# A change to a kernel

A Trainium2 kernel in Tile for eight cores. Each change is traced through the code before it is run; then its result is given, and at the end why.

## The inputs

From the reference program:

~~~python
kernel_name = 'mk_conv_attn_hybrid_d2_conv_nchw256_r2_6672eb'
~~~

The reference program's inputs, by name, type and shape, before any split over the cores:

~~~text
x: bfloat16 [8, 128, 32, 32]
L0_conv_Wq: bfloat16 [64, 128]
L0_conv_bq: bfloat16 [64]
L0_conv_Wk: bfloat16 [64, 128]
L0_conv_bk: bfloat16 [64]
L0_conv_Wv: bfloat16 [64, 128]
L0_conv_bv: bfloat16 [64]
L0_conv_Wo: bfloat16 [128, 64]
L0_conv_bo: bfloat16 [128]
L1_attn_W_in: bfloat16 [584, 128]
L1_attn_conv_w: bfloat16 [320, 4]
L1_attn_conv_b: bfloat16 [320]
L1_attn_dt_bias: bfloat16 [8]
L1_attn_A_log: bfloat16 [8]
L1_attn_Dp: bfloat16 [8]
L1_attn_gnorm_w: bfloat16 [256]
L1_attn_norm_w: bfloat16 [128]
L1_attn_W_out: bfloat16 [128, 256]
L1_ffn_router_w: bfloat16 [8, 128]
L1_ffn_w1: bfloat16 [8, 128, 128]
L1_ffn_b1: bfloat16 [8, 128]
L1_ffn_w2: bfloat16 [8, 128, 128]
L1_ffn_b2: bfloat16 [8, 128]
~~~

## The kernel

This version passes the check below. Lines that stand in the diff are not repeated here, as marked.

~~~python
import concourse.bass as bass
from concourse import mybir
AF = mybir.ActivationFunctionType
OP = mybir.AluOpType
BF = mybir.dt.bfloat16
F32 = mybir.dt.float32
EPS32 = 1.1920928955078125e-07
def input_shard_spec():
    return {"x": (("core_a", "core_b", "hbm"), None, None, None)}
def kernel(tc, ins, outs):
    nc = tc.nc
    V, A, G, P, SY = nc.vector, nc.scalar, nc.gpsimd, nc.tensor, nc.sync
    ins = {n: v[tuple(slice(None) for _ in v.shape)] for n, v in ins.items()}
    out = outs[0][tuple(slice(None) for _ in outs[0].shape)]
    from contextlib import ExitStack
    with ExitStack() as es:
        cp = es.enter_context(tc.sbuf_pool(name="const", bufs=1))
        wp = es.enter_context(tc.sbuf_pool(name="work", bufs=2))
        pp = es.enter_context(tc.psum_pool(name="ps", bufs=2))
        def ct(shape, dt, name):
            return cp.tile(shape, dt, name=name)
        def wt(shape, dt, name, bufs=2):
# ... lines 23 to 38 stand in the diff
        SY.dma_start(out=wo2[:], in_=ins["L0_conv_Wo"])
        bo = ct([128, 1], BF, "bo")
        SY.dma_start(out=bo[:], in_=ins["L0_conv_bo"].unsqueeze(1))
        win = ct([128, 5, 128], BF, "win")
        SY.dma_start(out=win[:, 0:4, :], in_=ins["L1_attn_W_in"][0:512].rearrange("(k p) d -> p k d", p=128))
# ... lines 44 to 57 stand in the diff
        SY.dma_start(out=wout[:], in_=ins["L1_attn_W_out"])
        rw8 = ct([8, 128], BF, "rw8")
        SY.dma_start(out=rw8[:], in_=ins["L1_ffn_router_w"])
        b18 = ct([8, 128], BF, "b18")
        SY.dma_start(out=b18[:], in_=ins["L1_ffn_b1"])
# ... lines 63 to 125 stand in the diff
        gs = ct([128, 2], F32, "gs")
        V.bn_aggr(out=gs[:], in_=st[:].rearrange("p a b -> p (a b)"))
        V.scalar_tensor_tensor(out=gs[:, 1:2], in0=gs[:, 0:1], scalar=gs[:, 0:1], in1=gs[:, 1:2],
                               op0=OP.mult, op1=OP.add)
        gps = ps([128, 2], F32, "sm")
        P.matmul(gps[:], lhsT=g4[:], rhs=gs[:], start=True, stop=True)
        gm = ct([128, 2], F32, "gm")
        V.tensor_copy(out=gm[:], in_=gps[:])
        gv = ct([128, 1], F32, "gv")
        V.scalar_tensor_tensor(out=gv[:], in0=gm[:, 0:1], scalar=gm[:, 0:1], in1=gm[:, 1:2],
                               op0=OP.mult, op1=OP.subtract)
# ... lines 137 to 145 stand in the diff
            V.tensor_scalar(out=xg[:, sl], in0=x_sb[:, sl], scalar1=gm[:, 0:1], scalar2=gr[:],
                            op0=OP.subtract, op1=OP.mult)
        wps = ps([128, 3, 64], BF, "sm")
        for i in range(3):
# ... lines 150 to 167 stand in the diff
            P.matmul(kp[:], lhsT=wT[:, 1, :], rhs=xg[:, 512 * h:512 * h + 512], start=True, stop=True)
            A.activation(out=k[0:64, 512 * h:512 * h + 512], in_=kp[:], func=AF.Identity, bias=bqk[:, 1:2])
            qp = ps([64, 512], F32, "s")
            P.matmul(qp[:], lhsT=wT[:, 0, :], rhs=xgp[:, 8 * h:8 * h + 8, :], start=True, stop=True)
            V.tensor_scalar(out=q[0:64, 512 * h:512 * h + 512], in0=qp[:], scalar1=bqk[:, 0:1], scalar2=None, op0=OP.add)
        vp = ps([128, 8, 64], F32, "acc")
# ... lines 174 to 179 stand in the diff
        wp1 = ps([128, 4, 128], BF, "sm")
        for i in range(4):
            P.transpose(wp1[:, i, :], win[:, i, :], I[:])
        A.activation(out=winT[:, 0:512], in_=wp1[:].rearrange("p a b -> p (a b)"), func=AF.Copy, scale=normf[:])
        wp2 = ps([128, 72], BF, "sm")
        P.transpose(wp2[:], win[0:72, 4, :], I[0:72, 0:72])
        A.activation(out=winT[:, 512:584], in_=wp2[:], func=AF.Copy, scale=normf[:])
        wz = ct([128, 256], BF, "wz")
        wx = ct([128, 320], BF, "wx")
        wdt = ct([128, 8], BF, "wdt")
        cps = ps([128, 512], F32, "s")
        P.matmul(cps[:], lhsT=C[:], rhs=winT[:, 0:512], start=True, stop=True)
        A.copy(out=wz[:], in_=cps[:, 0:256])
        A.copy(out=wx[:, 0:256], in_=cps[:, 256:512])
        cps2 = ps([128, 72], F32, "s")
        P.matmul(cps2[:], lhsT=C[:], rhs=winT[:, 512:584], start=True, stop=True)
        A.copy(out=wx[:, 256:320], in_=cps2[:, 0:64])
        A.copy(out=wdt[:], in_=cps2[:, 64:72])
        wk = ct([128, 4, 320], BF, "wk")
        for i in range(4):
            G.tensor_tensor(out=wk[:, i, :], in0=wx[:], in1=cw_bc[:, :, i], op=OP.mult)
        w1c = ct([128, 8, 128], BF, "w1c")
        for h in range(2):
            c1p = ps([128, 512], F32, "s")
            P.matmul(c1p[:], lhsT=C[:], rhs=w1[:, 4 * h:4 * h + 4, :], start=True, stop=True)
            A.copy(out=w1c[:, 4 * h:4 * h + 4, :], in_=c1p[:].rearrange("p (a b) -> p a b", a=4))
        rbp = ps([128, 16], BF, "sm")
        P.transpose(rbp[:, 0:8], rw8[:], I[0:8, 0:8])
        P.transpose(rbp[:, 8:16], b18[:], I[0:8, 0:8])
        rb = ct([128, 8], BF, "rb")
        V.tensor_copy(out=rb[:], in_=rbp[:, 0:8])
        b1T = ct([128, 8], F32, "b1T")
        V.tensor_copy(out=b1T[:], in_=rbp[:, 8:16])
        rcp = ps([128, 8], F32, "sm")
        P.matmul(rcp[:], lhsT=C[:], rhs=rb[:], start=True, stop=True)
        rwc = ct([128, 8], BF, "rwc")
        V.tensor_copy(out=rwc[:], in_=rcp[:])
        gnf = ct([128, 2], F32, "gnf")
        V.tensor_copy(out=gnf[:], in_=gnw[:])
        woutT = ct([128, 2, 128], BF, "woutT")
        wtp = ps([128, 2, 128], BF, "sm")
        for i in range(2):
            P.transpose(wtp[:, i, :], wout[:, 128 * i:128 * i + 128], I[:])
            V.tensor_scalar(out=woutT[:, i, :], in0=wtp[:, i, :], scalar1=gnf[:, i:i + 1], scalar2=None, op0=OP.mult)
# ... lines 224 to 274 stand in the diff
                P.matmul(sp[:, 0, i:i + 1], lhsT=src[:, 128 * i:128 * i + 128], rhs=ocol[:], start=True, stop=True)
                P.matmul(sp[:, 1, i:i + 1], lhsT=sq[:, 128 * i:128 * i + 128], rhs=ocol[:], start=True, stop=True)
            ms = wt([128, 2, 4], F32, "ms")
            V.tensor_copy(out=ms[:], in_=sp[:])
            m2 = wt([128, 4], F32, "m2")
            V.tensor_tensor(out=m2[:], in0=ms[:, 0, :], in1=ms[:, 0, :], op=OP.mult)
            var = wt([128, 4], F32, "var")
            V.tensor_tensor(out=var[:], in0=ms[:, 1, :], in1=m2[:], op=OP.subtract)
            return var
        def ln1(h):
            csl = slice(512 * h, 512 * h + 512)
            sq = wt([128, 512], BF, "sq")
            V.tensor_tensor(out=sq[:], in0=x1b[:, csl], in1=x1b[:, csl], op=OP.mult)
            var = ln_stats(x1b[:, csl], sq)
            a12 = wt([128, 2, 4], F32, "a12")
            V.tensor_scalar(out=var[:], in0=var[:], scalar1=0.0, scalar2=None, op0=OP.max)
# ... lines 291 to 299 stand in the diff
                    P.transpose(rp[:, w, 128 * i:128 * i + 128], r12[:, w, i:i + 1].to_broadcast([128, 128]), I[:])
            V.tensor_tensor(out=xs2[:, 4 + 512 * h:4 + 512 * h + 512], in0=x1b[:, csl], in1=rp[:, 1, :], op=OP.mult)
            V.tensor_tensor(out=xs1[:, csl], in0=x1b[:, csl], in1=rp[:, 0, :], op=OP.mult)
        def dtpath(h):
            dp = ps([128, 4, 8], F32, "sm")
            for i in range(4):
                t0 = 4 + 512 * h + 128 * i
                P.matmul(dp[:, i, :], lhsT=xs2[:, t0:t0 + 128], rhs=wdt[:], start=True, stop=True)
            u = wt([128, 4, 8], F32, "u")
            V.tensor_tensor(out=u[:], in0=dp[:], in1=s8f[:, 0, :].unsqueeze(1).to_broadcast([128, 4, 8]), op=OP.add)
# ... lines 310 to 317 stand in the diff
            V.tensor_tensor(out=a[:], in0=dt[:], in1=Abc[:].unsqueeze(1).to_broadcast([128, 4, 8]), op=OP.mult)
            ep = ps([128, 48], F32, "sm")
            P.matmul(ep[:, 0:32], lhsT=LE[:], rhs=a[:], start=True, stop=True)
            for c in range(2):
                for g in range(4):
# ... lines 323 to 342 stand in the diff
                T = 4 * h + i
                pa = ps([128, 320], F32, "s")
                P.matmul(pa[:], lhsT=orow[:], rhs=cb[:], start=True, stop=False)
# ... lines 346 to 352 stand in the diff
                    P.transpose(bcp[32 * g:32 * g + 32, 1, 128 * i:128 * i + 128], xB[:, 288:320], I[:])
# ... lines 354 to 360 stand in the diff
            V.tensor_copy(out=bct[:, 1, :], in_=bcp[:, 1, :])
            C4 = wt([128, 4, 512], BF, "C4")
            for g in range(4):
                V.tensor_scalar(out=C4[:, g, :], in0=bct[:, 1, :], scalar1=mG[:, g:g + 1], scalar2=None, op0=OP.mult)
            gp = ps([128, 4, 64], F32, "sm")
            for i in range(4):
                for c in range(2):
                    t0 = 128 * i + 64 * c
# ... lines 369 to 374 stand in the diff
                T = 4 * h + i
                xB, E = xBs[i], Es[i]
                xv = xB[:, 0:256].rearrange("p (h q) -> p h q", h=8)
                xdt = wt([128, 8, 32], BF, "xdt", 3)
# ... lines 379 to 386 stand in the diff
                for c in range(2):
                    hs = slice(64 * c, 64 * c + 64)
                    V.tensor_tensor(out=m2[hs, :, hs], in0=E[hs, :, :], in1=Gm[hs, i, :].unsqueeze(1).to_broadcast([64, 8, 64]), op=OP.mult)
# ... lines 390 to 396 stand in the diff
                        V.scalar_tensor_tensor(out=Sall[:, n + 1, hh, :], in0=Sall[:, n, hh, :],
                                               scalar=ec[:, 32 + 8 * c + 2 * i + hh:33 + 8 * c + 2 * i + hh],
                                               in1=lp[:, c, hh, :], op0=OP.mult, op1=OP.add)
                ip = ps([128, 4, 64], F32, "s")
                for c in range(2):
                    t0 = 128 * i + 64 * c
                    for g in range(4):
                        P.matmul(ip[64 * c:64 * c + 64, g, :], lhsT=C4[:, g, t0:t0 + 64],
                                 rhs=Sall[:, 2 * T + c, :, :].rearrange("p a b -> p (a b)"), start=True, stop=True)
                t1 = wt([128, 8, 32], BF, "t1", 3)
                V.tensor_tensor(out=t1[:], in0=ip[:].rearrange("p g (a b) -> p (g a) b", a=2),
                                in1=ec[:, 8 * i:8 * i + 8].unsqueeze(2).to_broadcast([128, 8, 32]), op=OP.mult)
                yp = ps([128, 8, 32], F32, "acc")
                P.matmul(yp[:], lhsT=I[:], rhs=dx[:], start=True, stop=False, skip_group_check=True)
                for hd in range(8):
                    P.matmul(yp[:, hd, :], lhsT=m2[:, hd, :], rhs=xdt[:, hd, :], start=False, stop=False, skip_group_check=True)
                P.matmul(yp[:], lhsT=I[:], rhs=t1[:], start=False, stop=True, skip_group_check=True)
                V.tensor_tensor(out=gg[:, i, :], in0=yp[:].rearrange("p a b -> p (a b)"), in1=szs[i][:], op=OP.mult)
                junk = wt([128, 256], BF, "junk")
                A.activation(out=junk[:], in_=gg[:, i, :], func=AF.Square, accum_out=ss[:, i:i + 1])
            V.tensor_scalar(out=ss[:], in0=ss[:], scalar1=1.0 / 256, scalar2=1e-5, op0=OP.mult, op1=OP.add)
            rr = wt([128, 4], F32, "rr")
            G.tensor_tensor(out=rr[:], in0=ss[:], in1=mhalf[:, 0:4], op=OP.pow)
            gtp = ps([128, 2, 512], BF, "acc")
            for i in range(4):
                V.tensor_scalar(out=gg[:, i, :], in0=gg[:, i, :], scalar1=rr[:, i:i + 1], scalar2=None, op0=OP.mult)
                for e in range(2):
                    P.transpose(gtp[:, e, 128 * i:128 * i + 128], gg[:, i, 128 * e:128 * e + 128], I[:])
            gT = wt([128, 2, 512], BF, "gT")
            V.tensor_copy(out=gT[:], in_=gtp[:])
            csl = slice(512 * h, 512 * h + 512)
            tp = ps([128, 512], F32, "acc")
            P.matmul(tp[:], lhsT=I[:], rhs=x1b[:, csl], start=True, stop=False)
            P.matmul(tp[:], lhsT=C[:], rhs=xs1[:, csl], start=False, stop=False)
            for e in range(2):
                P.matmul(tp[:], lhsT=woutT[:, e, :], rhs=gT[:, e, :], start=False, stop=(e == 1))
            t2 = wt([128, 512], BF, "t2")
            A.copy(out=t2[:], in_=tp[:])
            return t2
        def moe(h, t2):
            sq = wt([128, 512], BF, "sq")
            V.tensor_tensor(out=sq[:], in0=t2[:], in1=t2[:], op=OP.mult)
            var = ln_stats(t2, sq)
            V.tensor_scalar(out=var[:], in0=var[:], scalar1=0.0, scalar2=1e-5, op0=OP.max, op1=OP.add)
            r = wt([128, 4], BF, "r")
            G.tensor_tensor(out=r[:], in0=var[:], in1=mhalf[:, 0:4], op=OP.pow)
            rp = ps([128, 512], BF, "sm")
            for i in range(4):
                P.transpose(rp[:, 128 * i:128 * i + 128], r[:, i:i + 1].to_broadcast([128, 128]), I[:])
            ts = wt([128, 512], BF, "ts")
            V.tensor_tensor(out=ts[:], in0=t2[:], in1=rp[:], op=OP.mult)
            lp = ps([128, 4, 8], F32, "sm")
            for i in range(4):
                P.matmul(lp[:, i, :], lhsT=ts[:, 128 * i:128 * i + 128], rhs=rwc[:], start=True, stop=True)
            lg = wt([128, 4, 8], F32, "lg")
            V.tensor_copy(out=lg[:], in_=lp[:])
            m8 = wt([128, 4, 8], F32, "m8")
            for i in range(4):
                V.max(out=m8[:, i, :], in_=lg[:, i, :])
# ... lines 456 to 462 stand in the diff
            V.tensor_tensor(out=e1[:], in0=lg[:], in1=m8[:, :, 0:1].to_broadcast([128, 4, 8]), op=OP.is_equal)
            V.tensor_tensor(out=e1[:], in0=e1[:], in1=th[:].unsqueeze(2).to_broadcast([128, 4, 8]), op=OP.mult)
            e2 = wt([128, 4, 8], F32, "e2")
            V.tensor_tensor(out=e2[:], in0=lg[:], in1=m8[:, :, 1:2].to_broadcast([128, 4, 8]), op=OP.is_ge)
            V.tensor_tensor(out=e2[:], in0=e2[:], in1=c2[:].unsqueeze(2).to_broadcast([128, 4, 8]), op=OP.mult)
            cc = wt([128, 4, 8], BF, "cc")
            V.tensor_tensor(out=cc[:], in0=e2[:], in1=e1[:], op=OP.subtract)
            ctp = ps([8, 512], BF, "sm")
            for i in range(4):
                P.transpose(ctp[:, 128 * i:128 * i + 128], cc[:, i, :], I[:])
            cT = wt([8, 512], BF, "cT")
            V.tensor_copy(out=cT[:], in_=ctp[:])
            fp = ps([128, 512], F32, "acc")
            P.matmul(fp[:], lhsT=I[:], rhs=t2[:], start=True, stop=False)
            P.matmul(fp[:], lhsT=C[:], rhs=ts[:], start=False, stop=False)
            P.matmul(fp[:], lhsT=b2[:], rhs=cT[:], start=False, stop=False)
            for e in range(8):
# ... lines 480 to 486 stand in the diff
                hc = wt([128, 512], BF, "hc", 3)
                V.tensor_tensor(out=hc[:], in0=he[:], in1=bp[:], op=OP.mult)
# ... lines 489 to 502 stand in the diff
            incs = []
            for h in range(2):
                incs.append(cc.remote_dma_broadcast_einops(every[h][:], outb[:, 512 * h:512 * h + 512], remote_sem=cc.sems[h],
                                                           repeat="R p f -> S p R f"))
            for h in range(2):
                cc.wait_inc(cc.sems[h], incs[h], acquire=[every[h][:]])
        ov = out.rearrange("b c h w -> c b (h w)")
        for h in range(2):
            SY.dma_start(out=ov[:, :, 512 * h:512 * h + 512], in_=every[h][:])
~~~

## The check

Each version is built for the chip and then run in the instruction-level simulator with its race detector on. The run must end, and the outputs must be finite and agree with the reference within bounds. A version can fail by a data race, a semaphore race, a deadlock, NaN or inf, wrong values, a read of memory that it has not written, or a refusal by the build. The simulator fills memory that was never written with NaN and refuses most reads of bytes that still belong to an earlier tile. Tile gives a tile its slot at its first write; tiles of one tag take their slots in the order in which the code first writes them, while other ready work may be reordered; a deadlock over slots is found when the kernel is built.

## Change 1, to the kernel above

~~~diff
--- before.py
+++ after.py
@@ -23,16 +23,38 @@
             return wp.tile(shape, dt, name=name, bufs=bufs)
         def ps(shape, dt, tag):
             return pp.tile(shape, dt, name=tag, tag=tag, bufs={"s": 4, "acc": 2, "sm": 2}[tag])
+        phases = []
+        def act(ph, inst):
+            while len(phases) <= ph:
+                phases.append([])
+            if ph > 0:
+                for o in phases[ph - 1]:
+                    tc.add_manual_dep(inst.ins, o.ins.name, mybir.DependencyInfo(
+                        mybir.DependencyClass.NoSync, mybir.DependencyReason.DATA), reason="table order")
+            phases[ph].append(inst)
+        A.preload_act_table_set("natural_log_exp_and_others")
+        I = ct([128, 128], BF, "I")
+        G.memset(I[:], 0.0)
+        G.affine_select(out=I[:], in_=I[:], compare_op=OP.not_equal, fill=1.0, base=0,
+                        pattern=[[-1, 128]], channel_multiplier=1)
+        g4 = ct([128, 128], F32, "g4")
+        G.memset(g4[:], 0.25)
+        g4v = g4[:].rearrange("p (g r) -> p g r", r=4)
+        G.affine_select(out=g4v, in_=g4v, compare_op=OP.is_ge, fill=0.0, base=0,
+                        pattern=[[-4, 32], [0, 4]], channel_multiplier=1)
+        G.affine_select(out=g4v, in_=g4v, compare_op=OP.is_ge, fill=0.0, base=3,
+                        pattern=[[4, 32], [0, 4]], channel_multiplier=-1)
         x_sb = ct([128, 1024], BF, "x_sb")
         xin = ins["x"].rearrange("b c h w -> (b c) (h w)")
         SY.dma_start(out=x_sb[:, 0:512], in_=xin[:, 0:512])
         A.dma_start(out=x_sb[:, 512:1024], in_=xin[:, 512:1024])
         wqkv = ct([64, 3, 128], BF, "wqkv")
-        for i, n in enumerate(("L0_conv_Wq", "L0_conv_Wk", "L0_conv_Wv")):
-            SY.dma_start(out=wqkv[:, i, :], in_=ins[n])
+        SY.dma_start(out=wqkv[:, 0, :], in_=ins["L0_conv_Wq"])
+        A.dma_start(out=wqkv[:, 1, :], in_=ins["L0_conv_Wk"])
         bqk = ct([64, 2], BF, "bqk")
         SY.dma_start(out=bqk[:, 0:1], in_=ins["L0_conv_bq"].unsqueeze(1))
-        SY.dma_start(out=bqk[:, 1:2], in_=ins["L0_conv_bk"].unsqueeze(1))
+        A.dma_start(out=bqk[:, 1:2], in_=ins["L0_conv_bk"].unsqueeze(1))
+        SY.dma_start(out=wqkv[:, 2, :], in_=ins["L0_conv_Wv"])
         bv_bc = ct([128, 64], BF, "bv_bc")
         SY.dma_start(out=bv_bc[:], in_=ins["L0_conv_bv"].partition_broadcast(128))
         wo2 = ct([128, 64], BF, "wo2")
@@ -44,14 +66,14 @@
         SY.dma_start(out=win[0:72, 4, :], in_=ins["L1_attn_W_in"][512:584])
         normw = ct([128, 1], BF, "normw")
         SY.dma_start(out=normw[:], in_=ins["L1_attn_norm_w"].unsqueeze(1))
-        cw_bc = ct([128, 320, 4], BF, "cw_bc")
-        G.dma_start(out=cw_bc[:].rearrange("p a b -> p (a b)"),
-                    in_=ins["L1_attn_conv_w"].rearrange("a b -> (a b)").partition_broadcast(128))
-        cb = ct([1, 320], BF, "cb")
-        SY.dma_start(out=cb[:], in_=ins["L1_attn_conv_b"].unsqueeze(0))
         s8 = ct([128, 3, 8], BF, "s8")
         for i, n in enumerate(("L1_attn_dt_bias", "L1_attn_A_log", "L1_attn_Dp")):
             SY.dma_start(out=s8[:, i, :], in_=ins[n].partition_broadcast(128))
+        cw_bc = ct([128, 320, 4], BF, "cw_bc")
+        SY.dma_start(out=cw_bc[:].rearrange("p a b -> p (a b)"),
+                     in_=ins["L1_attn_conv_w"].rearrange("a b -> (a b)").partition_broadcast(128))
+        cb = ct([1, 320], BF, "cb")
+        SY.dma_start(out=cb[:], in_=ins["L1_attn_conv_b"].unsqueeze(0))
         gnw = ct([128, 2], BF, "gnw")
         SY.dma_start(out=gnw[:], in_=ins["L1_attn_gnorm_w"].rearrange("(k p) -> p k", p=128))
         wout = ct([128, 256], BF, "wout")
@@ -63,63 +85,58 @@
         b2 = ct([8, 128], BF, "b2")
         SY.dma_start(out=b2[:], in_=ins["L1_ffn_b2"])
         w1 = ct([128, 8, 128], BF, "w1")
-        G.dma_start(out=w1[:], in_=ins["L1_ffn_w1"].rearrange("e d f -> d e f"))
+        SY.dma_start(out=w1[:], in_=ins["L1_ffn_w1"].rearrange("e d f -> d e f"))
         w2 = ct([128, 8, 128], BF, "w2")
-        G.dma_start(out=w2[:], in_=ins["L1_ffn_w2"].rearrange("e f d -> f e d"))
-        I = ct([128, 128], BF, "I")
-        G.memset(I[:], 0.0)
-        G.affine_select(out=I[:], in_=I[:], compare_op=OP.not_equal, fill=1.0, base=0,
-                        pattern=[[-1, 128]], channel_multiplier=1)
+        SY.dma_start(out=w2[:], in_=ins["L1_ffn_w2"].rearrange("e f d -> f e d"))
+        q = ct([128, 1024], BF, "q")
+        k = ct([128, 1024], BF, "k")
+        G.memset(q[64:128, :], 0.0)
+        G.memset(k[64:128, :], 0.0)
+        G.memset(k[64:65, :], 1.0)
         nI = ct([128, 128], BF, "nI")
         V.tensor_scalar(out=nI[:], in0=I[:], scalar1=-1.0, scalar2=None, op0=OP.mult)
         C = ct([128, 128], BF, "C")
         V.tensor_scalar(out=C[:], in0=I[:], scalar1=-1.0 / 128, scalar2=None, op0=OP.add)
-        g4 = ct([128, 128], F32, "g4")
-        G.memset(g4[:], 0.25)
-        g4v = g4[:].rearrange("p (g r) -> p g r", r=4)
-        G.affine_select(out=g4v, in_=g4v, compare_op=OP.is_ge, fill=0.0, base=0,
-                        pattern=[[-4, 32], [0, 4]], channel_multiplier=1)
-        G.affine_select(out=g4v, in_=g4v, compare_op=OP.is_ge, fill=0.0, base=3,
-                        pattern=[[4, 32], [0, 4]], channel_multiplier=-1)
-        SU = ct([128, 128], BF, "SU")
-        G.memset(SU[:], 1.0)
-        G.affine_select(out=SU[:], in_=SU[:], compare_op=OP.is_gt, fill=0.0, base=0,
-                        pattern=[[-1, 128]], channel_multiplier=1)
-        V.memset(SU[64:128, 0:64], 0.0)
-        LE = ct([128, 128], BF, "LE")
-        G.memset(LE[:], 1.0)
-        G.affine_select(out=LE[:], in_=LE[:], compare_op=OP.is_ge, fill=0.0, base=0,
-                        pattern=[[1, 128]], channel_multiplier=-1)
-        V.memset(LE[0:64, 64:128], 0.0)
-        LT = ct([128, 64], BF, "LT")
-        V.tensor_copy(out=LT[0:64, :], in_=LE[0:64, 0:64])
-        V.tensor_copy(out=LT[64:128, :], in_=LE[64:128, 64:128])
-        mAB = ct([128, 2], F32, "mAB")
-        V.memset(mAB[:], 0.0)
-        V.memset(mAB[0:64, 0:1], 1.0)
-        V.memset(mAB[64:128, 1:2], 1.0)
-        onesAB = ct([128, 2, 32], BF, "onesAB")
-        V.memset(onesAB[:], 0.0)
-        V.memset(onesAB[0:64, 0, :], 1.0)
-        V.memset(onesAB[64:128, 1, :], 1.0)
-        mG = ct([128, 4], F32, "mG")
-        V.memset(mG[:], 0.0)
-        for g in range(4):
-            V.memset(mG[32 * g:32 * g + 32, g:g + 1], 1.0)
-        ocol = ct([128, 1], BF, "ocol")
-        V.memset(ocol[:], 1.0 / 128)
-        orow = ct([1, 128], BF, "orow")
-        V.memset(orow[:], 1.0)
-        mhalf = ct([128, 8], F32, "mhalf")
-        V.memset(mhalf[:], -0.5)
-        M2 = [ct([128, 8, 128], BF, f"M2_{i}") for i in range(3)]
-        for m in M2:
-            G.memset(m[:], 0.0)
-        def eps_tile(v, n):
-            t = ct([128, 1], F32, n)
-            V.memset(t[:], v)
-            return t
-        one_t = eps_tile(1.0, "one_t")
+        woT = ct([128, 2, 128], BF, "woT")
+        G.memset(woT[:], 0.0)
+        va = ct([128, 8, 65], BF, "va")
+        G.memset(va[:, :, 64:65], 1.0)
+        def consts():
+            SU = ct([128, 128], BF, "SU")
+            G.memset(SU[:], 1.0)
+            G.affine_select(out=SU[:], in_=SU[:], compare_op=OP.is_gt, fill=0.0, base=0,
+                            pattern=[[-1, 128]], channel_multiplier=1)
+            G.memset(SU[64:128, 0:64], 0.0)
+            LE = ct([128, 128], BF, "LE")
+            G.memset(LE[:], 1.0)
+            G.affine_select(out=LE[:], in_=LE[:], compare_op=OP.is_ge, fill=0.0, base=0,
+                            pattern=[[1, 128]], channel_multiplier=-1)
+            G.memset(LE[0:64, 64:128], 0.0)
+            LT = ct([128, 64], BF, "LT")
+            G.tensor_copy(out=LT[0:64, :], in_=LE[0:64, 0:64])
+            G.tensor_copy(out=LT[64:128, :], in_=LE[64:128, 64:128])
+            LTx = ct([128, 64, 8], BF, "LTx")
+            G.tensor_copy(out=LTx[:], in_=LT[:].unsqueeze(2).to_broadcast([128, 64, 8]))
+            onesAB = ct([128, 2, 32], BF, "onesAB")
+            G.memset(onesAB[:], 0.0)
+            G.memset(onesAB[0:64, 0, :], 1.0)
+            G.memset(onesAB[64:128, 1, :], 1.0)
+            mG = ct([128, 4], F32, "mG")
+            G.memset(mG[:], 0.0)
+            for g in range(4):
+                G.memset(mG[32 * g:32 * g + 32, g:g + 1], 1.0)
+            ocol = ct([128, 1], BF, "ocol")
+            G.memset(ocol[:], 1.0 / 128)
+            orow = ct([1, 128], BF, "orow")
+            G.memset(orow[:], 1.0)
+            mhalf = ct([128, 8], F32, "mhalf")
+            G.memset(mhalf[:], -0.5)
+            one_t = ct([128, 1], F32, "one_t")
+            G.memset(one_t[:], 1.0)
+            M2 = [ct([128, 8, 128], BF, f"M2_{i}") for i in range(3)]
+            for m in M2:
+                G.memset(m[:], 0.0)
+            return SU, LE, LT, LTx, onesAB, mG, ocol, orow, mhalf, one_t, M2
         st = ct([128, 2, 6], F32, "st")
         for h in range(2):
             V.bn_stats(out=st[:, h, :], in_=x_sb[:, 512 * h:512 * h + 512])
@@ -137,9 +154,9 @@
         V.tensor_scalar(out=gv[:], in0=gv[:], scalar1=-1.0, scalar2=0.0, op0=OP.mult, op1=OP.max)
         V.tensor_scalar(out=gv[:], in0=gv[:], scalar1=1e-5, scalar2=None, op0=OP.add)
         gl = ct([128, 1], F32, "gl")
-        A.activation(out=gl[:], in_=gv[:], func=AF.Ln)
+        act(0, A.activation(out=gl[:], in_=gv[:], func=AF.Ln))
         gr = ct([128, 1], F32, "gr")
-        A.activation(out=gr[:], in_=gl[:], func=AF.Exp, scale=-0.5)
+        act(0, A.activation(out=gr[:], in_=gl[:], func=AF.Exp, scale=-0.5))
         xg = ct([128, 1024], BF, "xg")
         for h in range(2):
             sl = slice(512 * h, 512 * h + 512)
@@ -150,18 +167,11 @@
             P.transpose(wps[:, i, :], wqkv[:, i, :], I[0:64, 0:64])
         wT = ct([128, 3, 64], BF, "wT")
         V.tensor_copy(out=wT[:], in_=wps[:])
-        woT = ct([128, 2, 128], BF, "woT")
-        V.memset(woT[:], 0.0)
         wops = ps([128, 128], BF, "sm")
         P.transpose(wops[0:64, :], wo2[:], I[:])
         P.transpose(wops[64:128, :], wo2[:], I[:])
         V.tensor_copy(out=woT[0:64, 0, :], in_=wops[0:64, :])
         V.tensor_copy(out=woT[64:128, 1, :], in_=wops[64:128, :])
-        q = ct([65, 1024], BF, "q")
-        k = ct([65, 1024], BF, "k")
-        V.memset(k[64:65, :], 1.0)
-        va = ct([128, 8, 65], BF, "va")
-        V.memset(va[:, :, 64:65], 1.0)
         xgp = xg[:].rearrange("p (c j) -> p j c", j=16)
         for h in range(2):
             kp = ps([64, 512], F32, "s")
@@ -174,6 +184,56 @@
         for m in range(8):
             P.matmul(vp[:, m, :], lhsT=xg[:, 128 * m:128 * m + 128], rhs=wT[:, 2, :], start=True, stop=True)
         V.tensor_tensor(out=va[:, :, 0:64], in0=vp[:], in1=bv_bc[:].unsqueeze(1).to_broadcast([128, 8, 64]), op=OP.add)
+        x1b = ct([128, 1024], BF, "x1b")
+        xs2 = ct([128, 4 + 1024], BF, "xs2")
+        V.memset(xs2[:, 0:4], 0.0)
+        xs1 = ct([128, 1024], BF, "xs1")
+        Sall = ct([128, 17, 2, 32], BF, "Sall")
+        V.memset(Sall[:, 0, :, :], 0.0)
+        every = [ct([128, 8, 512], BF, f"every{h}") for h in range(2)]
+        outb = ct([128, 1024], BF, "outb")
+        ops = {}
+        def attention(t):
+            h, i = t // 4, t % 4
+            csl = slice(512 * h, 512 * h + 512)
+            n0 = 128 * t
+            if i == 0:
+                ops[h] = ps([128, 4, 65], F32, "acc")
+            op = ops[h]
+            mx = wt([128, 2], F32, "mx", 3)
+            for mh in range(2):
+                sp = ps([128, 512], F32, "s")
+                P.matmul(sp[:], lhsT=q[:, n0:n0 + 128], rhs=k[:, 512 * mh:512 * mh + 512], start=True, stop=True)
+                V.tensor_reduce(out=mx[:, mh:mh + 1], in_=sp[:], axis=mybir.AxisListType.X, op=OP.max)
+            mxb = wt([128, 1], BF, "mxb", 3)
+            V.tensor_tensor(out=mxb[:], in0=mx[:, 0:1], in1=mx[:, 1:2], op=OP.max)
+            mp = ps([128, 128], F32, "sm")
+            P.matmul(mp[64:65, :], lhsT=mxb[:], rhs=nI[:], start=True, stop=True)
+            A.copy(out=q[64:65, n0:n0 + 128], in_=mp[64:65, :])
+            for mh in range(2):
+                sp = ps([128, 4, 128], F32, "s")
+                for m in range(4):
+                    mm = 4 * mh + m
+                    P.matmul(sp[:, m, :], lhsT=k[:, 128 * mm:128 * mm + 128], rhs=q[:, n0:n0 + 128], start=True, stop=True)
+                pt = wt([128, 4, 128], BF, "pt", 4)
+                act(0, A.activation(out=pt[:], in_=sp[:], func=AF.Exp, scale=0.125))
+                for m in range(4):
+                    P.matmul(op[:, i, :], lhsT=pt[:, m, :], rhs=va[:, 4 * mh + m, :],
+                             start=(mh == 0 and m == 0), stop=(mh == 1 and m == 3), skip_group_check=True)
+            if i < 3:
+                return
+            rc = wt([128, 4], F32, "rc")
+            V.reciprocal(out=rc[:], in_=op[:, :, 64])
+            on = wt([128, 4, 64], BF, "on")
+            V.tensor_tensor(out=on[:], in0=op[:, :, 0:64], in1=rc[:].unsqueeze(2).to_broadcast([128, 4, 64]), op=OP.mult)
+            yp = ps([128, 4, 2, 64], F32, "acc")
+            for jj in range(2):
+                P.matmul(yp[:, :, jj, :], lhsT=woT[:, jj, :], rhs=on[:], start=True, stop=True)
+            V.scalar_tensor_tensor(out=x1b[:, csl], in0=yp[:].rearrange("p a b c -> p (a b c)"), scalar=bo[:], in1=x_sb[:, csl],
+                                   op0=OP.add, op1=OP.add)
+        for t in range(8):
+            attention(t)
+        SU, LE, LT, LTx, onesAB, mG, ocol, orow, mhalf, one_t, M2 = consts()
         winT = ct([128, 584], BF, "winT")
         normf = ct([128, 1], F32, "normf")
         V.tensor_copy(out=normf[:], in_=normw[:])
@@ -224,51 +284,10 @@
         s8f = ct([128, 3, 8], F32, "s8f")
         V.tensor_copy(out=s8f[:], in_=s8[:])
         Abc = ct([128, 8], F32, "Abc")
-        A.activation(out=Abc[:], in_=s8f[:, 1, :], func=AF.Exp)
+        act(0, A.activation(out=Abc[:], in_=s8f[:, 1, :], func=AF.Exp))
         V.tensor_scalar(out=Abc[:], in0=Abc[:], scalar1=-1.0, scalar2=None, op0=OP.mult)
         Dbc = ct([128, 8, 32], BF, "Dbc")
         G.tensor_copy(out=Dbc[:], in_=s8f[:, 2, :].unsqueeze(2).to_broadcast([128, 8, 32]))
-        x1b = ct([128, 1024], BF, "x1b")
-        xs2 = ct([128, 4 + 1024], BF, "xs2")
-        V.memset(xs2[:, 0:4], 0.0)
-        xs1 = ct([128, 1024], BF, "xs1")
-        Sall = ct([128, 17, 2, 32], BF, "Sall")
-        V.memset(Sall[:, 0, :, :], 0.0)
-        every = [ct([128, 8, 512], BF, f"every{h}") for h in range(2)]
-        outb = ct([128, 1024], BF, "outb")
-        def attention(h):
-            csl = slice(512 * h, 512 * h + 512)
-            mx = wt([128, 4, 2], F32, "mx")
-            for i in range(4):
-                n0 = 512 * h + 128 * i
-                for mh in range(2):
-                    sp = ps([128, 512], F32, "s")
-                    P.matmul(sp[:], lhsT=q[0:64, n0:n0 + 128], rhs=k[0:64, 512 * mh:512 * mh + 512], start=True, stop=True)
-                    V.tensor_reduce(out=mx[:, i, mh:mh + 1], in_=sp[:], axis=mybir.AxisListType.X, op=OP.max)
-            mxb = wt([128, 4], BF, "mxb")
-            V.tensor_tensor(out=mxb[:], in0=mx[:, :, 0], in1=mx[:, :, 1], op=OP.max)
-            mp = ps([128, 512], F32, "sm")
-            for i in range(4):
-                P.matmul(mp[64:65, 128 * i:128 * i + 128], lhsT=mxb[:, i:i + 1], rhs=nI[:], start=True, stop=True)
-            A.copy(out=q[64:65, csl], in_=mp[64:65, :])
-            op = ps([128, 4, 65], F32, "acc")
-            for m in range(8):
-                sp = ps([128, 512], F32, "s")
-                P.matmul(sp[:], lhsT=k[:, 128 * m:128 * m + 128], rhs=q[:, csl], start=True, stop=True)
-                pt = wt([128, 512], BF, "pt", 4)
-                A.activation(out=pt[:], in_=sp[:], func=AF.Exp, scale=0.125)
-                for i in range(4):
-                    P.matmul(op[:, i, :], lhsT=pt[:, 128 * i:128 * i + 128], rhs=va[:, m, :],
-                             start=(m == 0 and i == 0), stop=(m == 7), skip_group_check=True)
-            rc = wt([128, 4], F32, "rc")
-            V.reciprocal(out=rc[:], in_=op[:, :, 64])
-            on = wt([128, 4, 64], BF, "on")
-            V.tensor_tensor(out=on[:], in0=op[:, :, 0:64], in1=rc[:].unsqueeze(2).to_broadcast([128, 4, 64]), op=OP.mult)
-            yp = ps([128, 4, 2, 64], F32, "acc")
-            for jj in range(2):
-                P.matmul(yp[:, :, jj, :], lhsT=woT[:, jj, :], rhs=on[:], start=True, stop=True)
-            V.scalar_tensor_tensor(out=x1b[:, csl], in0=yp[:].rearrange("p a b c -> p (a b c)"), scalar=bo[:], in1=x_sb[:, csl],
-                                   op0=OP.add, op1=OP.add)
         def ln_stats(src, sq):
             sp = ps([128, 2, 4], F32, "sm")
             for i in range(4):
@@ -291,9 +310,9 @@
             V.tensor_scalar(out=a12[:, 0, :], in0=var[:], scalar1=1e-5, scalar2=None, op0=OP.add)
             V.tensor_scalar(out=a12[:, 1, :], in0=var[:], scalar1=1.0 + EPS32, scalar2=EPS32 * 1e-5, op0=OP.mult, op1=OP.add)
             l12 = wt([128, 2, 4], F32, "l12")
-            A.activation(out=l12[:], in_=a12[:], func=AF.Ln)
+            act(2 * h, A.activation(out=l12[:], in_=a12[:], func=AF.Ln))
             r12 = wt([128, 2, 4], BF, "r12")
-            A.activation(out=r12[:], in_=l12[:], func=AF.Exp, scale=-0.5)
+            act(2 * h, A.activation(out=r12[:], in_=l12[:], func=AF.Exp, scale=-0.5))
             rp = ps([128, 2, 512], BF, "acc")
             for w in (1, 0):
                 for i in range(4):
@@ -310,8 +329,8 @@
             nab = wt([128, 4, 8], F32, "nab")
             V.scalar_tensor_tensor(out=nab[:], in0=u[:], scalar=-1.0, in1=u[:], op0=OP.mult, op1=OP.min)
             e = wt([128, 4, 8], F32, "e")
-            A.activation(out=e[:], in_=nab[:], func=AF.Exp)
-            A.activation(out=e[:], in_=e[:], func=AF.Ln, bias=one_t[:])
+            act(2 * h, A.activation(out=e[:], in_=nab[:], func=AF.Exp))
+            act(2 * h, A.activation(out=e[:], in_=e[:], func=AF.Ln, bias=one_t[:]))
             dt = wt([128, 4, 8], F32, "dt")
             V.scalar_tensor_tensor(out=dt[:], in0=u[:], scalar=0.0, in1=e[:], op0=OP.max, op1=OP.add)
             a = wt([128, 4, 8], BF, "a")
@@ -323,20 +342,18 @@
                     P.matmul(ep[32 * g:32 * g + 32, 32 + 8 * c:40 + 8 * c].rearrange("p (a b) -> p a b", a=4),
                              lhsT=onesAB[:, c, :], rhs=a[:, :, 2 * g:2 * g + 2], start=True, stop=True)
             ec = wt([128, 48], F32, "ec")
-            A.activation(out=ec[:], in_=ep[:], func=AF.Exp)
+            act(2 * h, A.activation(out=ec[:], in_=ep[:], func=AF.Exp))
             Es = []
             for i in range(4):
-                aL = wt([128, 8, 64], BF, "aL", 2)
-                eng = G if i % 2 else V
-                eng.tensor_tensor(out=aL[:], in0=a[:, i, :].unsqueeze(2).to_broadcast([128, 8, 64]),
-                                  in1=LT[:].unsqueeze(1).to_broadcast([128, 8, 64]), op=OP.mult)
-                Dp = ps([128, 512], F32, "s")
+                aL = wt([128, 64, 8], BF, "aL", 2)
+                V.tensor_tensor(out=aL[:], in0=a[:, i, :].unsqueeze(1).to_broadcast([128, 64, 8]), in1=LTx[:], op=OP.mult)
+                Dp = ps([128, 64, 8], F32, "s")
                 P.matmul(Dp[:], lhsT=SU[:], rhs=aL[:], start=True, stop=True)
                 E = wt([128, 8, 64], BF, "E", 8)
-                A.activation(out=E[:].rearrange("p a b -> p (a b)"), in_=Dp[:], func=AF.Exp)
+                act(2 * h, A.activation(out=E[:].rearrange("p a b -> p b a"), in_=Dp[:], func=AF.Exp))
                 Es.append(E)
             return dt, ec, Es
-        def ssm(h, dt, ec, Es):
+        def ssma(h):
             xBs, szs = [], []
             bcp = ps([128, 2, 512], BF, "acc")
             for i in range(4):
@@ -346,7 +363,7 @@
                 for kk in range(4):
                     P.matmul(pa[:], lhsT=xs2[:, 1 + kk + 128 * T:129 + kk + 128 * T], rhs=wk[:, kk, :], start=False, stop=(kk == 3))
                 xB = wt([128, 320], BF, "xB", 8)
-                A.activation(out=xB[:], in_=pa[:], func=AF.Silu)
+                act(2 * h + 1, A.activation(out=xB[:], in_=pa[:], func=AF.Silu))
                 xBs.append(xB)
                 P.transpose(bcp[0:32, 0, 128 * i:128 * i + 128], xB[:, 256:288], I[:])
                 for g in range(4):
@@ -354,7 +371,7 @@
                 pz = ps([128, 256], F32, "s")
                 P.matmul(pz[:], lhsT=xs2[:, 4 + 128 * T:132 + 128 * T], rhs=wz[:], start=True, stop=True)
                 sz = wt([128, 256], BF, "sz", 8)
-                A.activation(out=sz[:], in_=pz[:], func=AF.Silu)
+                act(2 * h + 1, A.activation(out=sz[:], in_=pz[:], func=AF.Silu))
                 szs.append(sz)
             bct = wt([128, 2, 512], BF, "bct")
             V.tensor_copy(out=bct[0:32, 0, :], in_=bcp[0:32, 0, :])
@@ -369,6 +386,8 @@
                     P.matmul(gp[64 * c:64 * c + 64, i, :], lhsT=bct[0:32, 0, t0:t0 + 64], rhs=C4[0:32, 0, t0:t0 + 64], start=True, stop=True)
             Gm = wt([128, 4, 64], BF, "Gm")
             V.tensor_tensor(out=Gm[:], in0=gp[:], in1=LT[:].unsqueeze(1).to_broadcast([128, 4, 64]), op=OP.mult)
+            return xBs, szs, C4, Gm
+        def ssmb(h, dt, ec, Es, xBs, szs, C4, Gm):
             gg = wt([128, 4, 256], BF, "gg")
             ss = wt([128, 4], F32, "ss")
             for i in range(4):
@@ -379,8 +398,6 @@
                 G.tensor_tensor(out=xdt[:], in0=xv, in1=dt[:, i, :].unsqueeze(2).to_broadcast([128, 8, 32]), op=OP.mult)
                 xw = wt([128, 8, 32], BF, "xw", 3)
                 G.tensor_tensor(out=xw[:], in0=xdt[:], in1=E[:, :, 63:64].to_broadcast([128, 8, 32]), op=OP.mult)
-                b2m = wt([128, 2, 32], BF, "b2m", 3)
-                G.tensor_tensor(out=b2m[:], in0=xB[:, 256:288].unsqueeze(1).to_broadcast([128, 2, 32]), in1=onesAB[:], op=OP.mult)
                 dx = wt([128, 8, 32], BF, "dx", 3)
                 G.tensor_tensor(out=dx[:], in0=xv, in1=Dbc[:], op=OP.mult)
                 m2 = M2[T % 3]
@@ -390,7 +407,7 @@
                 lp = ps([128, 2, 2, 32], F32, "sm")
                 for c in range(2):
                     for g in range(4):
-                        P.matmul(lp[32 * g:32 * g + 32, c, :, :], lhsT=b2m[:, c, :], rhs=xw[:, 2 * g:2 * g + 2, :], start=True, stop=True)
+                        P.matmul(lp[32 * g:32 * g + 32, c, :, :], lhsT=xB[64 * c:64 * c + 64, 256:288], rhs=xw[64 * c:64 * c + 64, 2 * g:2 * g + 2, :], start=True, stop=True)
                 for c in range(2):
                     n = 2 * T + c
                     for hh in range(2):
@@ -456,7 +473,7 @@
             dl = wt([128, 4], F32, "dl")
             V.tensor_tensor(out=dl[:], in0=m8[:, :, 1], in1=m8[:, :, 0], op=OP.subtract)
             th = wt([128, 4], F32, "th")
-            A.activation(out=th[:], in_=dl[:], func=AF.Tanh, scale=0.5)
+            act(4, A.activation(out=th[:], in_=dl[:], func=AF.Tanh, scale=0.5))
             c2 = wt([128, 4], F32, "c2")
             V.tensor_scalar(out=c2[:], in0=th[:], scalar1=0.5, scalar2=0.5, op0=OP.mult, op1=OP.add)
             e1 = wt([128, 4, 8], F32, "e1")
@@ -480,7 +497,7 @@
                 zp = ps([128, 512], F32, "s")
                 P.matmul(zp[:], lhsT=w1c[:, e, :], rhs=ts[:], start=True, stop=True)
                 he = wt([128, 512], BF, "he", 3)
-                A.activation(out=he[:], in_=zp[:], func=AF.Gelu, bias=b1T[:, e:e + 1])
+                act(4, A.activation(out=he[:], in_=zp[:], func=AF.Gelu, bias=b1T[:, e:e + 1]))
                 bp = ps([128, 512], BF, "sm")
                 for i in range(4):
                     P.transpose(bp[:, 128 * i:128 * i + 128], cc[:, i, e:e + 1].to_broadcast([128, 128]), I[:])
@@ -489,14 +506,14 @@
                 P.matmul(fp[:], lhsT=w2[:, e, :], rhs=hc[:], start=False, stop=(e == 7))
             csl = slice(512 * h, 512 * h + 512)
             V.tensor_copy(out=outb[:, csl], in_=fp[:])
-        attention(0)
-        attention(1)
         ln1(0)
         d0 = dtpath(0)
+        a0 = ssma(0)
         ln1(1)
         d1 = dtpath(1)
-        t20 = ssm(0, *d0)
-        t21 = ssm(1, *d1)
+        t20 = ssmb(0, *d0, *a0)
+        a1 = ssma(1)
+        t21 = ssmb(1, *d1, *a1)
         moe(0, t20)
         moe(1, t21)
         with tc.collective(replica_groups=[list(range(8))], shared_outs=[every[0][:], every[1][:]], sems=2) as cc:
~~~

### Trace

1. The hunks, in order.
   - Setup: adds `phases`, `act`, a table preload; `I` and `g4` move up; DMAs are spread over SY and A.
   - Loads: `s8`, `cw_bc`, `cb` are reordered; `cw_bc`, `w1`, `w2` leave the G queue.
   - Constants: `q`, `k` become 128 partitions; `woT`, `va` get their memsets from G; `SU`, `LE`, `LT`, `onesAB`, `mG`, `ocol`, `orow`, `mhalf`, `one_t` and `M2` move into `consts()`, with new `LTx` and without `mAB`.
   - Group norm: `Ln` and `Exp` are wrapped in `act(0, ...)`.
   - `attention(t)`: 8 trips of 128 queries, tags s, sm, acc; `consts()` follows it.
   - `ln1`, `dtpath`: wrapped activations; `aL` and `Dp` become [128,64,8].
   - `ssm` is split into `ssma` and `ssmb`; `b2m` is removed and `lp` takes half-partition operands.
   - `moe` activations get phase 4; the call order changes.

2. Does each moved constant have a writer before its first read? `attention` uses `q`, `k`, `nI`, `va`, `woT`, `bo` and `x_sb`, all written above the loop. `SU`, `LE`, `LTx`, `onesAB`, `mG`, `ocol`, `orow`, `mhalf`, `one_t` and `M2` are bound by the `consts()` return before `ln1(0)`, and the tuple order matches the unpacking. `mAB` and `eps_tile` have no remaining printed reader. The constant fills on G touch SBUF only, so they are legal there.

3. Does the padded score matmul read unwritten bytes? `G.memset(q[64:128, :], 0.0)` and the same for `k` cover rows 64 to 127, then `k[64:65]` becomes 1. Rows 0 to 63 come from both trips of the projection loop. For t=0 the first scores multiply q row 64 (0) by k row 64 (1), adding 0. Then `A.copy` puts the negative maximum in columns 0 to 127 of row 64. At t=4 the columns are 512 to 639, still zero until their own copy. At t=7 they are 896 to 1023. Each trip has its own columns, so the padding contributes nothing wrong.

4. Does a `start` destroy a sum in `op`? The tile is 4 × 65 × 4 = 1040 bytes, one bank. For i=0 the start comes at mh=0, m=0 and seven more matmuls add. Trip i=1 then starts and clears the bank's bits. The Trainium skill (PSUM page) says such a clear leaves data in place, and group i=0 has no further matmul in code order. The groups no longer interleave, unlike the removed loop with its single start. TensorE writes land in issue order, so this holds if the traced order is kept; the values for i=0 to 2 survive until `reciprocal`.

5. Are shapes right in the new score layout? `sp[:, m, :]` is keys by queries, 4 × 128 × 4 = 2048 bytes, one bank. `pt[:, m, :]` as `lhsT` gives queries by 65, matching `op[:, i, :]`. Each of the four matmuls is its own start/stop. In `acc`, `vp`, `ops[0]`, `yp`, `ops[1]` alternate over two slots, and every earlier holder has a reader that ends before its slot is needed.

6. Can the `act` edges form a cycle? The calls give phases 0 (group norm, attention, `Abc`, `ln1(0)`, `dtpath(0)`), 1 (`ssma(0)`), 2 (`ln1(1)`, `dtpath(1)`), 3 (`ssma(1)`), 4 (`moe`). Each new instruction names instructions written earlier, so with the new instruction as the later end the edges follow program order. `ssma(0)` reads `xs2` up to column 129 + 3 + 384 = 516 (exclusive), exactly what `ln1(0)` wrote. Slots: E holds 4 + 4 in 8, xB and sz 4 + 4 in 8, C4, Gm, dt and ec two each. `bcp` is drained in `ssma` before `ssmb` fills acc. No wait points backward.

7. Is the decay layout consistent? `aL[s,l,h]` is `a[s,h]` times `LTx[s,l,h]`. `Dp` is 64 × 8 × 4 = 2048 bytes. The output view `p a b -> p b a` of E is [128,64,8], so `E[p,h,l]` receives `Dp[p,l,h]`. The readers `E[:, :, 63:64]` and `E[hs, :, :]` still see head by position. The values are unchanged.

8. The `lp` matmuls now read `lhsT=xB[64 * c:64 * c + 64, 256:288]` and `rhs=xw[64 * c:64 * c + 64, 2 * g:2 * g + 2, :]`. Contraction over one half equals the old masked contraction over 128, so the sum is right. Start partitions 0 and 64 are legal. But c=0 occupies array rows 0 to 63 and c=1 rows 64 to 127. Do both write one bank? `lp` is [128,2,2,32] F32, 512 bytes, one bank. For T=0: c=0, g=0 writes partitions 0 to 31, bytes 0 to 255; g=1, 2, 3 write the other quadrants; then c=1, g=0 writes partitions 0 to 31, bytes 256 to 511 of the same bank.

9. Does something order those two row tiles? No printed line puts a wait between c=0 and c=1; no other engine touches `lp` until the `scalar_tensor_tensor` reads. They follow each other on the TensorE queue only. The Trainium skill (PSUM page) says different row tiles cannot access one PSUM bank at the same time, that software must synchronise them, and that such writes on one bank and quadrant raise a collision or leave wrong sums. Its TensorE page says matmuls on distinct row groups run concurrently, starting about 4 ns apart. In-order completion therefore does not separate the accesses. Tile's same-bank handling gives two TensorE instructions queue order only, which does not cover different row tiles.

10. Is the same hazard elsewhere? In `gp` both operands start at partition 0, so c changes only the column tile. `ip` contracts all 128 partitions. `pa` mixes K=1 with K=128, but both use row group 0, so they cannot run side by side. The old `lp` contracted all 128 partitions through `b2m`, which kept one row tile. The new `lp` is alone in using disjoint row groups on one bank, and it does so on all 8 values of T.

11. Weighing: attention, constants, table phases and slots close. The open place is `lp`, where row tiles 0 and 64 write one bank and the same quadrants with no ordering beyond the queue. It stands on every schedule, because only the TensorE queue orders the two groups. The values in code order would be right, so a detected PSUM bank conflict is the likely first failure; the remaining doubt is whether the detector models row-tile concurrency at this distance of four matmuls.

Verdict before the run: it fails with a data race (chance of passing: 36 in 100).

### Result

The version failed with a data race.

~~~text
concourse.bass_interp.WorkerRaceCondition: Worker process crashed during simulation: 1 (exit code 1), 2 (exit code 1), 3 (exit code 1), 4 (exit code 1), 5 (exit code 1), 6 (exit code 1), 7 (exit code 1), 8 (exit code 1)
Worker 1 raised bass_rust.PsumBankConflict: PSUM bank conflict (core 0): PE WRITE(sm_894) and the earlier PE WRITE(sm_894) both use PSUM bank 1, partitions 0-31, and nothing orders them: the earlier instruction is PE instruction #641 and engine PE is only synchronized with PE instructions through #603. PSUM collision: two Tensor Engine matmuls from different row tiles (stationary operands at SBUF partitions 0 and 64, tiling mode 64x32) write the same PSUM bank quadrant (partitions 0-31 and 0-31) without ordering. The PE array runs different row tiles of one tiling mode concurrently; on trn2 th [cut]
Prior Instruction I-895 :  PE Matmult out=[dt.float32@sm_894_set:[[128, 32], [1, 64]]] in=[dt.bfloat16@xw_888_set:[[256, 64], [1, 64]], dt.bfloat16@xB_715_set+256:[[320, 64], [1, 32]]] start_tensor_calc=True stop_tensor_calc=True tile_size=(64, 32) tile_position=(0, 0) ldweights=False  layer=timed_kernel
Current Instruction I-899 :  PE Matmult out=[dt.float32@sm_894_set+64:[[128, 32], [1, 64]]] in=[dt.bfloat16@xw_888_set+16384:[[256, 64], [1, 64]], dt.bfloat16@xB_715_set+20736:[[320, 64], [1, 32]]] start_tensor_calc=True stop_tensor_calc=True tile_size=(64, 32) tile_position=(64, 0) ldweights=False  layer=timed_kernel
Prior Instruction Traceback:
File "kernel.py", line 514, in kernel
t20 = ssmb(0, *d0, *a0)
File "kernel.py", line 410, in ssmb
P.matmul(lp[32 * g:32 * g + 32, c, :, :], lhsT=xB[64 * c:64 * c + 64, 256:288], rhs=xw[64 * c:64 * c + 64, 2 * g:2 * g + 2, :], start=True, stop=True)
~~~

## Trying a fix

Steps 8 and 9 found this fault: the message's I-895 (`c=0`, tile position (0, 0)) and I-899 (`c=1`, position (64, 0)) write `sm_894`, bank 1, partitions 0-31, unordered. A repair must give each row tile its own bank. Step 10 leaves no second printed place.

~~~diff
--- before.py
+++ after.py
@@ -405,8 +405,8 @@
                     hs = slice(64 * c, 64 * c + 64)
                     V.tensor_tensor(out=m2[hs, :, hs], in0=E[hs, :, :], in1=Gm[hs, i, :].unsqueeze(1).to_broadcast([64, 8, 64]), op=OP.mult)
-                lp = ps([128, 2, 2, 32], F32, "sm")
+                lp = [ps([128, 2, 32], F32, "sm") for c in range(2)]
                 for c in range(2):
                     for g in range(4):
-                        P.matmul(lp[32 * g:32 * g + 32, c, :, :], lhsT=xB[64 * c:64 * c + 64, 256:288], rhs=xw[64 * c:64 * c + 64, 2 * g:2 * g + 2, :], start=True, stop=True)
+                        P.matmul(lp[c][32 * g:32 * g + 32, :, :], lhsT=xB[64 * c:64 * c + 64, 256:288], rhs=xw[64 * c:64 * c + 64, 2 * g:2 * g + 2, :], start=True, stop=True)
                 for c in range(2):
                     n = 2 * T + c
@@ -414,5 +414,5 @@
                         V.scalar_tensor_tensor(out=Sall[:, n + 1, hh, :], in0=Sall[:, n, hh, :],
                                                scalar=ec[:, 32 + 8 * c + 2 * i + hh:33 + 8 * c + 2 * i + hh],
-                                               in1=lp[:, c, hh, :], op0=OP.mult, op1=OP.add)
+                                               in1=lp[c][:, hh, :], op0=OP.mult, op1=OP.add)
                 ip = ps([128, 4, 64], F32, "s")
                 for c in range(2):
~~~

Two live `sm` tiles lie in different banks, so row tiles 0 and 64 no longer meet. The PSUM total stays 4 + 2 + 2 = 8 banks. Both `sm` slots are now taken per trip, but each is freed by its `scalar_tensor_tensor` reads, which need no later `sm` tile, so no deadlock is expected. The remaining risk is a fault in `moe` or the regrouped attention sums that the first error hid. Chance of passing: 87 in 100.

The patched version passed the check.

The run confirms that two `sm` tiles per trip hold the two row tiles apart, without a slot deadlock; the patched version was not run on a chip. The patch cures the fault and keeps the halved contraction without `b2m`. It gives up room: `lp` fills both `sm` slots in each trip. "A repair must give each row tile its own bank" is too strong: a wait between the two groups, or one row tile, would also do.

## Why change 1 failed

The deciding rule is in the Trainium skill's PSUM page: different row tiles may not access one bank and quadrant at the same time, and software must order them. Before the change, the masked `b2m` over all 128 partitions kept every `lp` matmul on one row tile, so queue order was enough. On a chip the skill reports error 1004 at four or more fp32 columns per matmul; here there are 64.

The trace in hindsight. The forecast was right, and steps 8 and 9 decided it.

Step 6 concludes that "the edges follow program order" on the condition that the new instruction is the later end of each edge. The phases do rise in call order: `ssma(0)`, with phase 1, is called before `ln1(1)` and `dtpath(1)` with phase 2. No printed line shows which argument of `add_manual_dep` is the later end, so the trace left that as a condition.

The result settles step 11's doubt: the detector does model row tiles four matmuls apart. The run of the patched version shows that the check accepts the `act` edges and the regrouped attention sums.

To carry over. When a matmul's contraction is cut into partition slices that start at different row tiles of one tiling mode, check that outputs of different row tiles do not share a PSUM bank and quadrant without a wait or an explicit drain; TensorE queue order does not separate them.
